# A change to a kernel

A Trainium2 kernel in Tile for eight cores. Each change is traced through the code before it is run; then its result is given, and at the end why.

## The inputs

From the reference program:

~~~python
kernel_name = 'mk_vit_tower_d1_tok_img512_r4_93eed6'
~~~

The reference program's inputs, by name, type and shape, before any split over the cores:

~~~text
x: bfloat16 [16, 3, 96, 96]
L0_tok_w: bfloat16 [128, 768]
L0_tok_b: bfloat16 [128]
L0_attn_w_q_u: bfloat16 [128, 512]
L0_attn_w_k_u: bfloat16 [128, 512]
L0_attn_w_v_u: bfloat16 [128, 512]
L0_attn_w_q_c: bfloat16 [128, 512]
L0_attn_w_k_c: bfloat16 [128, 512]
L0_attn_w_v_c: bfloat16 [128, 512]
L0_attn_w_out: bfloat16 [512, 128]
L0_ffn_Wg: bfloat16 [128, 8]
L0_ffn_W1: bfloat16 [8, 128, 512]
L0_ffn_b1: bfloat16 [8, 512]
L0_ffn_W2: bfloat16 [8, 512, 128]
L0_ffn_b2: bfloat16 [8, 128]
~~~

## The kernel

This version passes the check below.

~~~python
import concourse.bass as bass
from concourse import mybir
BF = mybir.dt.bfloat16
F32 = mybir.dt.float32
U32 = mybir.dt.uint32
ACT = mybir.ActivationFunctionType
ALU = mybir.AluOpType
AX = mybir.AxisListType
NEG = -1.0e30
EPS = 1e-5
EPS_HI = 0.0179443359375
EPS_LO = -5.5789947509765625e-05
def input_shard_spec():
    return {"x": (("core_a", "core_b", "hbm"), None, None, None)}
def kernel(tc, ins, outs):
    nc = tc.nc
    with (
        tc.sbuf_pool(name="sb", bufs=1) as sb,
        tc.psum_pool(name="ps", bufs=1) as ps,
        tc.manual_schedule(),
    ):
        _body(tc, nc, ins, outs, sb, ps)
def _body(tc, nc, ins, outs, sb, ps):
    x = ins["x"]
    out = outs[0]
    PE, DVE, AC, PL, SP = nc.tensor, nc.vector, nc.scalar, nc.gpsimd, nc.sync
    def f2(t):
        return t.rearrange("p a b -> p (a b)")
    def S(name, shape, dt=BF):
        return sb.tile(shape, dt, name=name)
    def P(name, shape, bank, dt=F32):
        return ps.tile(shape, dt, name=name, offset=bank * 2048)
    def mm(o, l, r, start, stop):
        PE.matmul(o, l, r, start=start, stop=stop, skip_group_check=True)
    w_sb = S("w_sb", [128, 2048])
    x_sb = S("x_sb", [128, 24, 96])
    wT = S("wT", [128, 16, 130])
    SP.dma_start(out=w_sb[:, 0:768], in_=ins["L0_tok_w"][:, :])
    xv = x[:, :, :, :].rearrange("b c (hp ph) w -> ph (b c hp) w", ph=16)
    ones1 = S("ones1", [128, 128])
    def fill_x(e, p0, p1, g, v):
        e.memset(x_sb[p0:p1, g:g + 6].rearrange("p a b -> p (a b)").bitcast(U32), v)
    PL.memset(ones1[:], 1.0)
    fill_x(DVE, 32, 64, 18, 0x3F803F80)
    DVE.memset(w_sb[:, 768:1016], 0.0)
    fill_x(DVE, 32, 64, 0, 0x3F803F80)
    fill_x(PL, 64, 128, 18, 0)
    fill_x(DVE, 64, 128, 0, 0)
    DVE.memset(w_sb[:, 1784:2048], 0.0)
    DVE.memset(wT[:, 7:16].rearrange("p a b -> p (a b)").bitcast(U32), 0)
    def load_x(e, c, g0, g1):
        e.dma_start(out=x_sb[16 * c:16 * c + 16, g0:g1, :], in_=xv[:, 6 * c + g0:6 * c + g1, :])
    load_x(AC, 0, 0, 24)
    load_x(SP, 1, 0, 24)
    load_x(SP, 2, 0, 6)
    load_x(PL, 2, 18, 24)
    PL.dma_start(out=w_sb[:, 768:769], in_=ins["L0_tok_b"][:].unsqueeze(1))
    AC.preload_act_table_set("natural_log_exp_and_others")
    wts = {}
    for nme in ["k_u", "q_u", "v_u", "q_c", "k_c", "w_out", "v_c"]:
        if nme == "w_out":
            wo = S("wo", [128, 4, 128])
            SP.dma_start(out=wo[:], in_=ins["L0_attn_w_out"][:, :].rearrange("(c p) e -> p c e", p=128))
            continue
        wts[nme] = S("w" + nme, [128, 512])
        SP.dma_start(out=wts[nme][:], in_=ins["L0_attn_w_" + nme][:, :])
    w1 = S("w1", [128, 8, 512])
    w2 = S("w2", [128, 32, 128])
    w1v = ins["L0_ffn_W1"][:, :, :].rearrange("e d f -> d e f")
    w2v = ins["L0_ffn_W2"][:, :, :].rearrange("e (fb f) d -> f (e fb) d", f=128)
    SP.dma_start(out=w1[:], in_=w1v)
    SP.dma_start(out=w2[:], in_=w2v)
    ident = S("ident", [128, 128])
    cmat = S("cmat", [128, 129])
    mq = S("mq", [128, 128])
    nid = S("nid", [128, 128])
    onesm = S("onesm", [128, 128])
    zero1 = S("zero1", [128, 1])
    maskc = S("maskc", [128, 4, 36])
    masks = S("masks", [128, 4, 36])
    maska = S("maska", [128, 36])
    maskr = S("maskr", [128, 36])
    a_t = S("a_t", [128, 8, 64])
    vuT = S("vuT", [128, 4, 2, 64])
    p_bds = [S(f"p_bd{i}", [128, 4, 72]) for i in range(2)]
    vT = S("vT", [128, 4, 2, 64])
    sq = S("sq", [128, 2, 64])
    b1t = S("b1t", [128, 128])
    b2t = S("b2t", [128, 128])
    two72 = S("two72", [128, 72])
    epst = S("epst", [128, 1], F32)
    wg = S("wg", [128, 8])
    mhalf = S("mhalf", [72, 1], F32)
    PL.memset(mhalf[:], -0.5)
    DVE.memset(zero1[:], 0.0)
    DVE.memset(cmat[:, 128:129], 1.0 / 128)
    DVE.memset(epst[:], EPS)
    DVE.memset(onesm[:], 1.0 / 128)
    DVE.memset(sq[:], 0.0)
    PL.affine_select(
        out=ident[:], in_=ones1[:], pattern=[[-1, 128]], compare_op=ALU.is_equal,
        fill=0.0, base=0, channel_multiplier=1,
    )
    PL.memset(b1t[:], 0.0)
    PL.dma_start(out=wg[:], in_=ins["L0_ffn_Wg"][:, :])
    PL.dma_start(out=b1t[0:32, :], in_=ins["L0_ffn_b1"][:, :].rearrange("e (fb f) -> (e fb) f", f=128))
    mrs = S("mrs", [128, 72])
    epsr = S("epsr", [128, 1])
    DVE.memset(mrs[:], 0.0)
    DVE.memset(epsr[:], 0.0)
    DVE.memset(epsr[0:1], EPS_HI)
    DVE.memset(epsr[32:33], EPS_LO)
    DVE.tensor_scalar(cmat[:, 0:128], ident[:], 1.0 / 128, None, ALU.subtract)
    for im in range(2):
        sl = slice(64 * im, 64 * im + 64)
        PL.affine_select(
            out=masks[sl], in_=zero1[sl].unsqueeze(1).broadcast_to([64, 4, 36]),
            pattern=[[0, 4], [-1, 36]], compare_op=ALU.is_gt, fill=NEG, base=0, channel_multiplier=1,
        )
    for im in range(2):
        sl = slice(64 * im, 64 * im + 64)
        PL.affine_select(
            out=maska[sl], in_=ones1[sl, 0:36], pattern=[[1, 36]], compare_op=ALU.is_ge,
            fill=0.0, base=0, channel_multiplier=-1,
        )
    for im in range(2):
        sl = slice(64 * im, 64 * im + 64)
        PL.affine_select(
            out=maskc[sl], in_=zero1[sl].unsqueeze(1).broadcast_to([64, 4, 36]),
            pattern=[[0, 4], [-1, 36]], compare_op=ALU.is_ge, fill=NEG, base=0, channel_multiplier=1,
        )
    PL.memset(b2t[:], 0.0)
    for t in p_bds:
        PL.memset(t[:], 0.0)
    PL.memset(two72[:], 2.0)
    PL.dma_start(out=b2t[0:8, :], in_=ins["L0_ffn_b2"][:, :])
    ndum = [0]
    def warm(n, bank):
        dm = P(f"dm{ndum[0]}", [128, 128], bank)
        ndum[0] += 1
        for _ in range(n):
            mm(dm[:], ones1[:], ones1[:], True, True)
    warm(21, 7)
    DVE.tensor_copy(w_sb[:, 1016:1784], w_sb[:, 0:768])
    DVE.memset(vuT[:], 0.0)
    def wv(q, n):
        return w_sb[:, q:q + 16 * n - 15:16]
    e0, e1 = AC.copy, DVE.tensor_copy
    pw = P("pwS", [64, 2, 129], 0)
    mm(pw[0:63, 0, :], wv(7, 63), cmat[:], True, True)
    mm(pw[0:63, 1, :], wv(15, 63), cmat[:], True, True)
    e0(wT[0:63, 7:16:8, 0:129], pw[0:63])
    for g, (a, b, c, d, ev) in enumerate([
        (1, 2, 9, 10, e1), (2, 4, 10, 12, e0), (4, 6, 12, 14, e1), (6, None, 14, 2, e0),
    ]):
        st = 1 if b else -6
        qs = range(a, b or -1, st)
        n = len(qs)
        pw = P(f"pwT{g}", [128, 2, 129], g + 1)
        for j, q in enumerate(qs):
            mm(pw[:, j, :], wv(q, 128), cmat[:], True, True)
        ev(wT[:, a:b:st, 0:129], pw[:, 0:n])
        ev(wT[0:64, c:d:st, 0:129], pw[64:128, 0:n])
    qord = [7, 15, 1, 9, 2, 3, 10, 11, 4, 5, 12, 13, 6, 0, 14, 8]
    x4 = x_sb[:, :, :].rearrange("p h (wp q) -> p q (h wp)", q=16)
    hT = P("hT", [128, 72], 6)
    def xs(q):
        return x4[0:128, q].rearrange("p (b t) -> p b t", t=36)[:, 0:4:3]
    for i, q in enumerate(qord):
        mm(hT[:].rearrange("p (b t) -> p b t", b=2), wT[0:128, q, 0:128], xs(q), i == 0, i == 15)
    hc = S("hc", [128, 72])
    sqv = sq[:, :, 0:36]
    AC.copy(hc[:], hT[:])
    AC.activation(sqv, hT[:].rearrange("p (a b) -> p a b", a=2), ACT.Square)
    hlo = S("hlo", [128, 72])
    DVE.memset(a_t[:], 0.0)
    DVE.memset(vT[:], 0.0)
    DVE.tensor_scalar(mq[:], ident[:], -0.25, None, ALU.mult)
    DVE.tensor_scalar(nid[:], ident[:], -1.0, None, ALU.mult)
    wgm = P("wgm", [128, 80], 3)
    mrp = wgm[0:1, 8:80]
    def mrow(i0, i1):
        for i in range(i0, i1):
            q = qord[i]
            mm(mrp.rearrange("p (b t) -> p b t", b=2), wT[0:128, q, 128:129], xs(q), i == 0, i == 15)
    pj = {}
    vb = P("vb", [128, 384], 4)
    varp = vb[:, 0:73]
    part = {"k_u": vb[:, 128:200], "v_u": vb[:, 256:328]}
    def proj(nme, bank):
        pt = P("p" + nme, [128, 4, 72], bank)
        for blk in range(4):
            o = part[nme][:] if blk == 0 and nme in part else pt[:, blk, :]
            mm(o, wts[nme][:, 128 * blk:128 * blk + 128], hc[:], True, True)
        pj[nme] = pt
    mrow(0, 8)
    proj("k_u", 0)
    mm(varp[:, 0:72], onesm[:], sqv, True, True)
    mm(varp[:, 72:73], sq[:].rearrange("p a b -> p (a b)"), onesm[:, 0:1], True, True)
    proj("v_u", 1)
    proj("q_c", 5)
    proj("q_u", 2)
    lnv = S("lnv", [128, 73], F32)
    rst = S("rst", [128, 73], F32)
    qk = {n: S("s" + n, [128, 4, 72]) for n in ["k_u", "q_u", "q_c", "k_c"]}
    AC.activation(qk["k_u"][:, 0], part["k_u"][:], ACT.Copy, scale=1.0 / 16)
    AC.activation(lnv[:], varp[:], ACT.Ln, bias=epst[:])
    AC.copy(vuT[:, 0, :, 0:36], part["v_u"][:].rearrange("p (b c) -> p b c", b=2))
    AC.activation(rst[:], lnv[:], ACT.Exp, scale=-0.5)
    rcol = rst[:, 72:73]
    rb = rst[:, 0:72].unsqueeze(1).broadcast_to([128, 4, 72])
    DVE.tensor_scalar(qk["k_u"][:, 1:4], pj["k_u"][:, 1:4], 1.0 / 16, None, ALU.mult)
    DVE.tensor_copy(vuT[:, 1:4, :, 0:36], pj["v_u"][:, 1:4].rearrange("p a (b c) -> p a b c", b=2))
    DVE.tensor_tensor(qk["q_c"][:], pj["q_c"][:], rb, ALU.mult)
    DVE.tensor_tensor(qk["q_u"][:], pj["q_u"][:], rb, ALU.mult)
    DVE.tensor_tensor(hlo[:], hT[:], hc[:], ALU.subtract)
    wgc = S("wgc", [128, 9])
    DVE.memset(wgc[:, 8:9], 0.0)
    wgp = wgm[:, 0:8]
    mrow(8, 16)
    mm(wgp, cmat[:, 0:128], wg[:], True, True)
    AC.preload_act_table_set("exp_and_others")
    PL.tensor_scalar(maskr[:], maska[:], rcol, None, ALU.mult)
    womn = S("womn", [128, 4])
    wt = wo
    n = 128
    while n > 16:
        n //= 2
        nx = S(f"wt{n}", [128, 4, n], F32)
        PL.tensor_tensor(nx[:], wt[:, :, 0:n], wt[:, :, n:2 * n], ALU.add)
        wt = nx
    def scores(p, hp, lname, rname, start):
        for hh in range(4):
            for im in range(2):
                mm(
                    p[64 * im:64 * im + 36, 36 * hh:36 * hh + 36],
                    qk[lname][64 * hp:64 * hp + 64, hh, 36 * im:36 * im + 36],
                    qk[rname][64 * hp:64 * hp + 64, hh, 36 * im:36 * im + 36],
                    start, True,
                )
    sg = P("sg", [128, 2, 512], 0)
    for hp in range(2):
        mm(sg[:, hp, 0:144], ident[:], f2(masks[:]), True, False)
    aps = []
    for hp, bank in ((0, 5), (1, 4)):
        a = P(f"ap{hp}", [128, 144], bank)
        for hh in range(4):
            for im in range(2):
                mm(
                    a[64 * im:64 * im + 64, 36 * hh:36 * hh + 36],
                    vuT[64 * hp:64 * hp + 64, hh, im],
                    qk["q_c"][64 * hp:64 * hp + 64, hh, 36 * im:36 * im + 36],
                    True, True,
                )
        aps.append(a)
    for hp in range(2):
        scores(sg[:, hp, :], hp, "k_u", "q_u", False)
    proj("k_c", 6)
    proj("v_c", 2)
    scp = [P(f"sc{hp}", [128, 144], (7, 0)[hp]) for hp in range(2)]
    def cmask(hp):
        for im in range(2):
            sl = slice(64 * hp, 64 * hp + 64)
            mm(scp[hp][64 * im:64 * im + 64], ident[sl, sl], f2(maskc[sl]), True, False)
    th = S("th", [128, 2, 4, 36])
    for hp in range(2):
        AC.activation(f2(th[:, hp]), sg[:, hp, 0:144], ACT.Tanh, scale=rcol)
    for hp in range(2):
        DVE.tensor_tensor(
            a_t[:, 4 * hp:4 * hp + 4, 0:36],
            aps[hp][:].rearrange("p (b c) -> p b c", b=4),
            maskr[:].unsqueeze(1).broadcast_to([128, 4, 36]),
            ALU.mult,
        )
    DVE.tensor_copy(wgc[:, 0:8], wgp)
    wos = S("wos", [128, 4], F32)
    DVE.tensor_tensor(qk["k_c"][:], pj["k_c"][:], rb, ALU.mult)
    DVE.tensor_reduce(wos[:], wt[:], AX.X, ALU.add)
    DVE.tensor_scalar(womn[:], wos[:], -1.0 / 128, None, ALU.mult)
    sus = []
    for hp, bank in ((0, 5), (1, 4)):
        su = P(f"su{hp}", [128, 4, 36], bank)
        sus.append(su)
    def s_u(hp, rhs, start):
        for hh in range(4):
            for im in range(2):
                sl = slice(64 * im, 64 * im + 64)
                mm(sus[hp][sl, hh, :], a_t[sl, 4 * hp + hh, :], rhs(sl, hh), start and hh == 0, not start)
    for hp in range(2):
        s_u(hp, lambda sl, hh: ones1[sl, 0:36], True)
        if hp:
            cmask(0)
        s_u(hp, lambda sl, hh: th[sl, hp, hh, :], False)
    cmask(1)
    for hp in range(2):
        scores(scp[hp], hp, "q_c", "k_c", False)
    t2 = S("t2", [128, 2, 144], F32)
    pv = pj["v_c"][:].rearrange("p a (b c) -> p a b c", b=2)
    AC.copy(vT[:, 0:2, :, 0:36], pv[:, 0:2])
    for hp in range(2):
        AC.activation(t2[:, hp], f2(sus[hp][:]), ACT.Tanh, scale=1.0 / 32)
    AC.copy(vT[:, 2:4, :, 0:36], pv[:, 2:4])
    AC.copy(mrs[0:1], mrp)
    vws = [S(f"vw{i}", [128, 4, 128]) for i in range(2)]
    def vhead(hp, hh):
        return vT[64 * hp:64 * hp + 64, hh].rearrange("p a b -> p (a b)")
    vwp0a = P("vwp0a", [128, 2, 128], 1)
    vwp1a = P("vwp1a", [128, 2, 128], 6)
    vwpt = [[vwp0a], [vwp1a]]
    def vwp(h0, h1):
        for mean in (False, True):
            for hh in range(h0, h1):
                for hp in range(2):
                    sl = slice(64 * hp, 64 * hp + 64)
                    o = vwpt[hp][hh // 2][:, hh % 2, :]
                    r = womn[sl, hh:hh + 1].broadcast_to([64, 128]) if mean else wo[sl, hh, :]
                    mm(o, vhead(hp, hh), r, not mean and hh % 2 == 0, mean)
    vwp(0, 2)
    AC.activation(vws[0][:, 0:2], vwp0a[:], ACT.Copy, scale=rcol)
    wotp = P("wotp", [128, 4, 128], 2)
    woT = S("woT", [128, 4, 128])
    def wo_t(h0, h1):
        for hh in range(h0, h1):
            mm(wotp[:, hh, :] if hh < 3 else gwp[:, 64:192], wo[:, hh, :], ident[:], True, True)
    u = S("u", [128, 2, 144])
    for hp in range(2):
        DVE.scalar_tensor_tensor(u[:, hp], t2[:, hp], 1.0, f2(sus[hp][:]), ALU.add, ALU.mult)
    gw = S("gw", [128, 68])
    b1c = gw[:, 0:32]
    wog = gw[:, 32:68].rearrange("p (e h) -> p h e", h=4)
    gwp = P("gwp", [128, 192], 4)
    for hp in range(2):
        mm(scp[hp][:], mq[:], u[:, hp], False, False)
        wo_t(*((0, 3), (3, 4))[hp])
    AC.copy(woT[:, 0:3], wotp[:, 0:3])
    m = S("m", [128, 2, 4])
    zv = [t[:].rearrange("p (h k) -> p h k", k=36) for t in scp]
    for hp in range(2):
        DVE.tensor_reduce(m[:, hp], zv[hp], AX.X, ALU.max)
    def sub_max(hp):
        mm(zv[hp], nid[:], m[:, hp].unsqueeze(2).broadcast_to([128, 4, 36]), False, True)
    DVE.tensor_scalar(gw[:, 64:68], wos[:], 1.0 / 128, None, ALU.mult)
    DVE.tensor_copy(woT[:, 3], gwp[:, 64:192])
    for hp in range(2):
        sub_max(hp)
    gwv = gwp[:, 32:64].rearrange("p (e h) -> p h e", h=4)
    vwp0b = P("vwp0b", [128, 2, 128], 1)
    vwp1b = P("vwp1b", [128, 2, 128], 5)
    vwpt[0].append(vwp0b)
    vwpt[1].append(vwp1b)
    vwp(2, 4)
    mm(gwp[:, 0:32], b1t[:], ident[:, 0:32], True, True)
    for hh in range(4):
        mm(gwv[:, hh, :], woT[:, hh, :], wgc[:, 0:8], True, True)
    vgpt = [P(f"vgp{hp}", [128, 36], (6, 2)[hp]) for hp in range(2)]
    vgps = [t[:, 0:36].rearrange("p (h e) -> p h e", e=9) for t in vgpt]
    vwg = S("vwg", [128, 8, 9])
    pe = S("pe", [128, 2, 36, 4])
    sm = S("sm", [128, 2, 4], F32)
    rs = S("rs", [128, 2, 4])
    pn = S("pn", [128, 2, 36, 4])
    for hp in range(2):
        AC.activation(pe[:, hp].rearrange("p k h -> p h k"), zv[hp], ACT.Exp, scale=0.125)
    AC.activation(vws[1][:, 0:2], vwp1a[:], ACT.Copy, scale=rcol)
    AC.copy(gw[:, 0:64], gwp[:, 0:64])
    accb = P("acc", [72, 384], 7)
    acc = accb[:, 0:129]
    def fill(n):
        for _ in range(n):
            mm(accb[:, 256:384], two72[:], ones1[:], False, False)
    mm(acc[:, 128:129], two72[:], epsr[:], True, True)
    mm(accb[:, 256:384], two72[:], ones1[:], True, False)
    mm(acc[:, 0:128], hc[:], ident[:], True, False)
    mm(acc[:, 0:128], hlo[:], ident[:], False, False)
    AC.activation(vws[1][:, 2:4], vwp1b[:], ACT.Copy, scale=rcol)
    AC.activation(vws[0][:, 2:4], vwp0b[:], ACT.Copy, scale=rcol)
    for hp in range(2):
        DVE.tensor_reduce(sm[:, hp], pe[:, hp].rearrange("p k h -> p h k"), AX.X, ALU.add)
    for hp in range(2):
        with nc.allow_low_precision(reason="softmax weights are rounded to bf16 next"):
            DVE.reciprocal(rs[:, hp], sm[:, hp])
    for hp in range(2):
        DVE.tensor_tensor(pn[:, hp], pe[:, hp], rs[:, hp].unsqueeze(1).broadcast_to([128, 36, 4]), ALU.mult)
    for _ in range(2):
        mm(accb[0:64, 256:384], two72[:, 0:64], ones1[:], False, False)
    for hp in range(2):
        p_bd = p_bds[hp]
        ptps = [P(f"ptp{hp}{im}", [128, 4, 36], ((4, 3), (5, 0))[hp][im]) for im in range(2)]
        for im in range(2):
            for hh in range(4):
                mm(ptps[im][64 * im:64 * im + 36, hh, :], pn[:, hp, :, hh],
                   ident[:, 64 * im:64 * im + 36], True, True)
        for h0 in (0, 2):
            DVE.tensor_copy(p_bd[0:36, h0:h0 + 2, 0:36], ptps[0][0:36, h0:h0 + 2])
            AC.copy(p_bd[64:100, h0:h0 + 2, 36:72], ptps[1][64:100, h0:h0 + 2])
    for hp in range(2):
        for hh in range(4):
            mm(vgps[hp][:, hh, :], vhead(hp, hh), wog[64 * hp:64 * hp + 64, hh, :], True, True)
    for hp in range(2):
        DVE.tensor_scalar(vwg[:, 4 * hp:4 * hp + 4], vgps[hp], rcol, None, ALU.mult)
    lg = P("lg", [72, 9], 1)
    mm(lg[:], hc[:], wgc[:], True, False)
    mm(lg[:, 8:9], mrs[:], ones1[:, 0:1], False, False)
    for h in range(8):
        mm(acc[:, 0:128], p_bds[h // 4][:, h % 4, :], vws[h // 4][:, h % 4, :], False, h == 7)
    for h in range(8):
        mm(lg[:], p_bds[h // 4][:, h % 4, :], vwg[:, h, :], False, h == 7)
    groups = [(1, 1, 3), (2, 2, 3), (4, 3, 3), (1, 1, 3), (2, 2, 3), (4, 2, 2), (6, 1, 1)]
    b0s = [sum(nb * per for _, nb, per in groups[:i]) for i in range(len(groups))]
    fps = {}
    def region(gi):
        bank, nb, per = groups[gi]
        fps[gi] = P(f"f{gi}", [128, nb, 512], bank)
    def bias(gi, ks=None):
        bank, nb, per = groups[gi]
        if ks is None:
            region(gi)
        for k in ks or range(nb):
            s0 = b0s[gi] + k * per
            mm(fps[gi][:, k, 0:144 * per], b1t[:], ident[:, s0:s0 + per].unsqueeze(2).broadcast_to([128, per, 144]), True, False)
    def lay_bias(gi, ks=None):
        bank, nb, per = groups[gi]
        region(gi)
        for k in ks or range(nb):
            s0 = b0s[gi] + k * per
            DVE.tensor_copy(
                fps[gi][:, k, 0:144 * per].rearrange("p (a b) -> p a b", a=per),
                b1c[:, s0:s0 + per].unsqueeze(2).broadcast_to([128, per, 144]),
            )
    ss = S("ss", [72, 1], F32)
    sq2 = S("sq2", [72, 129])
    rs2 = S("rs2", [72, 1], F32)
    h2s = S("h2s", [72, 128])
    mx8 = S("mx8", [72, 8], F32)
    df = S("df", [72, 1], F32)
    idf = S("idf", [72, 72])
    dgt = S("dgt", [72, 72])
    hsr = S("hsr", [72, 128])
    hsn = S("hsn", [72, 128])
    xT = S("xT", [128, 2, 72])
    AC.activation(sq2[:], acc, ACT.Square, scale=128 ** -0.5, accum_out=ss[:])
    PL.tensor_tensor(rs2[:], ss[:], mhalf[:], ALU.pow)
    for gi in (1, 2):
        bias(gi)
    AC.copy(h2s[:], acc[:, 0:128])
    DVE.max(mx8[:], lg[:, 0:8])
    DVE.tensor_tensor(df[:], mx8[:, 0:1], mx8[:, 1:2], ALU.subtract)
    mcol = S("mcol", [72, 1], F32)
    DVE.tensor_copy(mcol[:], lg[:, 8:9])
    DVE.tensor_scalar(idf[:], ident[0:72, 0:72], df[:], 0.5, ALU.mult, ALU.mult)
    AC.activation(dgt[:], idf[:], ACT.Tanh, scale=rs2[:])
    DVE.tensor_scalar(hsr[:], h2s[:], rs2[:], 0.5, ALU.mult, ALU.mult)
    DVE.tensor_scalar(hsn[:], h2s[:], rs2[:], -0.5, ALU.mult, ALU.mult)
    AC.preload_act_table_set("gelu_and_others")
    xTp = P("xTp", [128, 2, 72], 0)
    mm(xTp[:], hsr[:], ident[0:72, 0:72].unsqueeze(1).broadcast_to([72, 2, 72]), True, False)
    for i in range(2):
        mm(xTp[:, i], (hsr, hsn)[i][:], dgt[:], False, True)
    bias(0)
    DVE.tensor_copy(xT[:], xTp[:])
    mdg = S("mdg", [72, 72])
    DVE.tensor_scalar(mdg[:], ident[0:72, 0:72], mcol[:], None, ALU.mult)
    def ffn1(gi):
        bank, nb, per = groups[gi]
        for j in range(nb * per):
            blk = b0s[gi] + j
            mm(fps[gi][:, j // per, 144 * (j % per):144 * (j % per) + 144],
               w1[:, blk // 4, 128 * (blk % 4):128 * (blk % 4) + 128], f2(xT[:]), False, True)
    gs = {}
    gv = {}
    def gelu(gi):
        bank, nb, per = groups[gi]
        n = nb * per
        g = S(f"g{gi}", [128, n, 144])
        AC.activation(g[:].rearrange("p (a b) c -> p a (b c)", a=nb), fps[gi][:, :, 0:144 * per], ACT.Gelu)
        gv[gi] = g
    accT = P("accT", [128, 72], 0)
    def ffn2(gi, j0=0):
        bank, nb, per = groups[gi]
        n = nb * per
        for j in range(j0, n):
            blk = b0s[gi] + j
            if gi < 5:
                mm(accT[:], w2[:, blk, :], gs[gi, j], blk == 0, blk == b0s[5] - 1)
            else:
                mm(acc[:, 0:128], gs[gi, j], w2[:, blk, :], False, False)
    def gsum(gi, j0=0, j1=None):
        j1 = j1 or gv[gi].shape[1]
        t = S(f"gs{gi}_{j0}", [128, j1 - j0, 72])
        DVE.tensor_tensor(t[:], gv[gi][:, j0:j1, 0:72], gv[gi][:, j0:j1, 72:144], ALU.add)
        for j in range(j0, j1):
            gs[gi, j] = t[:, j - j0, :]
    def both(gi, j, last):
        for i in range(2):
            mm(acc[:, 0:128], gv[gi][:, j, 72 * i:72 * i + 72], w2[:, b0s[gi] + j, :], False, last and i == 1)
    for gi in range(3):
        ffn1(gi)
        gelu(gi)
    mm(acc[:, 0:128], mdg[:], ones1[0:72, :], False, False)
    mm(acc[:, 0:128], two72[:], b2t[:], False, False)
    lay_bias(3)
    gsum(0)
    ffn1(3)
    gelu(3)
    ffn2(0)
    gsum(1)
    bias(4)
    ffn1(4)
    gelu(4)
    ffn2(1)
    gsum(2, 0, 5)
    gsum(2, 5, 9)
    lay_bias(6)
    bias(5)
    ffn1(5)
    gelu(5)
    ffn2(2)
    ffn1(6)
    gelu(6)
    gsum(3)
    ffn2(3)
    for j in range(2):
        for i in range(2):
            mm(accT[:], w2[:, b0s[4] + j, :], gv[4][:, j, 72 * i:72 * i + 72], False, False)
    gsum(4, 2, 6)
    ffn2(4, 2)
    gsum(5, 1, 4)
    accS = S("accS", [128, 72])
    DVE.tensor_copy(accS[:], accT[:])
    both(5, 0, False)
    both(6, 0, False)
    for j in range(1, 4):
        mm(acc[:, 0:128], gs[5, j], w2[:, b0s[5] + j, :], False, False)
    mm(acc[:, 0:128], accS[:], ident[:], False, True)
    ob = S("ob", [72, 128])
    AC.copy(ob[:], acc[:, 0:128])
    every = S("every", [36, 8, 256])
    with tc.collective(replica_groups=[list(range(8))], shared_outs=[every[:]], sems=1) as cc:
        (recv,) = cc.sems
        inc = cc.remote_dma_broadcast_einops(
            every[:], ob[:], remote_sem=recv, repeat="R (q two) f -> S q R (two f)", sizes={"two": 2}
        )
        cc.wait_inc(recv, inc, acquire=[every[:]])
    SP.dma_start(out=out[:, :, :].flatten().rearrange("(r q f) -> q r f", r=8, q=36), in_=every[:])
~~~

## The check

Each version is built for the chip and then run in the instruction-level simulator with its race detector on. The run must end, and the outputs must be finite and agree with the reference within bounds. A version can fail by a data race, a semaphore race, a deadlock, NaN or inf, wrong values, a read of memory that it has not written, or a refusal by the build. The simulator fills memory that was never written with NaN and refuses most reads of bytes that still belong to an earlier tile. Tile gives a tile its slot at its first write; tiles of one tag take their slots in the order in which the code first writes them, while other ready work may be reordered; a deadlock over slots is found when the kernel is built. The race detector takes semaphore waits and drains, with what follows from them, as order. Queue order serves between TensorE's matmuls and transposes, except in the row-tile case below; on another engine it does not order a compute instruction's write after an earlier compute instruction's read, whatever the distance. It also counts as data races, when nothing orders them, two engines on one PSUM bank and 32-partition quadrant, reads included; two matmuls from different row tiles of one tiling mode into one bank and quadrant; and two Pool instructions in which different Q7 cores both read or both write the same 16 partitions, the cores being counted from each operand's start partition. A wait on an engine's compute instruction covers its earlier compute instructions. Most reads of SBUF or PSUM bytes last written under another tensor's name are refused, padding included.

## Change 1, to the kernel above

~~~diff
--- before.py
+++ after.py
@@ -186,7 +186,7 @@
     pj = {}
     vb = P("vb", [128, 384], 4)
     varp = vb[:, 0:73]
-    part = {"k_u": vb[:, 128:200], "v_u": vb[:, 256:328]}
+    part = {"k_u": P("pk0", [128, 72], 7)[:], "v_u": vb[:, 256:328]}
     def proj(nme, bank):
         pt = P("p" + nme, [128, 4, 72], bank)
         for blk in range(4):
~~~

### Trace

1. The diff has one hunk. `part["k_u"]` changes from columns 128:200 of `vb` (bank 4) to a new PSUM tile `pk0`, [128, 72] fp32, at offset 7*2048. `part["v_u"]` stays at `vb[:, 256:328]`. Bank 4 loses one writer and one reader and bank 7 gains one of each. No loop, semaphore or dtype is touched.

2. Shape and name. 72 fp32 columns are 288 bytes, inside one 2 KiB bank. `proj` builds names as `"p" + nme`: `pk_u`, `pv_u`, `pq_c`, `pq_u`, `pk_c`, `pv_c`. None is `pk0`, and no other `P(` call uses that name. The stored value is an AP, and `part[nme][:]` slices an AP again, just as it did when the entry was a slice of `vb`. The dict is built once, so one tile is made.

3. Who writes `pk0` before its read? In `proj("k_u", 0)`, blk 0 takes `o = part[nme][:]` and issues `mm(o, wts["k_u"][:, 0:128], hc[:], True, True)`. K is 128, M is 128 and N is 72, so every one of the 128 x 72 elements is written with start set. Blocks 1 to 3 go to `pt[:, 1..3]` in bank 0. The only reader is `AC.activation(qk["k_u"][:, 0], part["k_u"][:], ACT.Copy, scale=1.0 / 16)`, on exactly those bytes under that name. The DVE reader takes `pj["k_u"][:, 1:4]`, so the unwritten block 0 of bank 0 stays unread.

4. Who holds bank 7 earlier? `warm(21, 7)` makes `dm0`, [128, 128], written by 21 matmuls and never read. `pk0` is first written after them on the same engine. Both use full 128-row operands, so no different row tiles meet. The Trainium skill's PSUM page states that matmuls start and complete in program order, which settles this write after write. Could stale accumulation enter? The start flag clears the bits of the whole bank over four quadrants and overwrites; `dm0` is dead by then.

5. Who holds bank 7 next? `scp[0]` is `sc0` at bank 7, first written by `cmask(0)`, well after the scores. Is the ScalarE read of `pk0` ordered before that write? `sc0` occupies `pk0`'s bytes, so its first write depends on the release of `pk0`, which depends on all accessors, the `AC.activation` included; Tile emits that wait. There is also a data path: `scores(sg[:, hp, :], hp, "k_u", "q_u", False)` reads `qk["k_u"][:, 0]` on TensorE before `cmask(0)`, so TensorE has already waited for that activation to finish.

6. Could the new tenancy make a cycle? The activation needs only the blk 0 matmul, which needs `hc` and `wk_u`. It is the next ScalarE instruction with PSUM input after the `hT` square. `cmask(0)` comes later on TensorE than everything the activation needs. The chain `dm0`, `pk0`, `sc0`, `acc` runs forward only.

7. Bank conflicts in bank 7: between the `pk0` matmul and `cmask(0)`, do other instructions touch it? `proj("v_u", 1)`, `proj("q_c", 5)`, `proj("q_u", 2)`, `mrow` (bank 3), `sg` (banks 0 and 1), `ap0`/`ap1` (5 and 4), `pk_c` (6) and `pv_c` (2) do not. ScalarE reads bank 7 alone there.

8. Bank 4 after the removal. Writers in `vb` are now the two `varp` matmuls and the v_u blk 0 matmul, all single groups with start set and disjoint columns, so no open partial sum is cleared. Did the removed k_u read carry a wait that `lnv` relied on? `AC.activation(lnv[:], varp[:], ...)` reads after all three writes in program order, and Tile tracks deps per bank within a tensor, so it gets its own wait on TensorE, the v_u write included. Columns 128:200 of `vb` are now unwritten, but nothing reads them.

9. Bank 4's next tenant `ap1` follows the release of `vb`, which covers the `lnv` and `vuT` reads. That is unchanged except for one fewer accessor.

10. Later bank 7 reads: `zv[0]` covers 144 columns, all written by `cmask(0)` on both 64-partition halves. `acc` reads columns 0:129, written after `sc0`. No `pk0` byte is read through another name.

11. Values: the same product lands at another address and is scaled by 1/16 as before. The riskiest new access is the `cmask(0)` write over `pk0`; the `scores` read of `qk["k_u"]` ahead of it, with the tile release, closes it. No fault was found, and the forecast is a pass.

Verdict before the run: it passes the check (chance of passing: 95 in 100).

### Result

The version passed the check.

## Why change 1 passed

A near version deadlocked:

~~~text
concourse.bass_interp.DeadlockException: Deadlock detected!
Tile pk0_271 (needed by I-281, InstMatmult from kernel.py::34) is waiting for a slot of tag 'offset=12288 bytes=2048 bufs=1 align_bytes=32' of pool 'ps' (bufs=1); all of that tag's slots are held by hT_244.
If the tiles on a line above must be live at the same time, raise bufs= for their tag or give some of them another tag.
If tiles on the same bytes must be live at the same time, give one of them other bytes, for example with offset= or a larger ring window.
Core 0, ins I-282, InstMatmult from kernel.py::34 deadlocked waiting for instruction I-281, InstMatmult from kernel.py::34 to start in instruction I-282
[cut]
~~~

From that version to this one:

~~~diff
--- before.py
+++ after.py
@@ -187,5 +187,5 @@
     vb = P("vb", [128, 384], 4)
     varp = vb[:, 0:73]
-    part = {"k_u": P("pk0", [128, 72], 6)[:], "v_u": vb[:, 256:328]}
+    part = {"k_u": P("pk0", [128, 72], 7)[:], "v_u": vb[:, 256:328]}
     def proj(nme, bank):
         pt = P("p" + nme, [128, 4, 72], bank)
~~~

The new tile's first write waits until the earlier tenant of its bank is released, so the place to break is who still has to read that tenant. The rule comes from the message: `pk0` waits for a slot whose tag is held until release.

Bank 7's earlier tenant is `dm0`. It is touched only by the matmuls of `warm(21, 7)`, all before `proj("k_u", 0)` on TensorE, and nothing reads it. Its release therefore depends on nothing behind `pk0`. The next tenant, `sc0`, is first written by `cmask(0)`. By then the only reader of `pk0`, the `qk["k_u"][:, 0]` activation, has been needed by `scores(sg[:, hp, :], hp, "k_u", "q_u", False)`.

The near version puts `pk0` at offset=12288, bank 6, and the message says the slots are held by `hT_244`. There `DVE.tensor_tensor(hlo[:], hT[:], hc[:], ALU.subtract)` still has to read `hT`. On the queue of DVE it stands behind the reads of `pj["k_u"]` and the multiplies by `rb`. Those need the `k_u` and `varp` matmuls, which are queued on TensorE behind the blocked `pk0` write. The message names the holder; this loop through `hlo` is likely, read from the code. Choosing bank 7 removes it.

On a chip. No chip run of this version is shown, and a pass in the simulator leaves that open.

The trace in hindsight. Step 6 decided it, with step 4: `dm0` is "never read", so its release waits on no later instruction, and the chain of bank 7 "runs forward only". Step 9 miscounts: `vb` loses two accessors, the k_u blk 0 matmul and the activation that read it (step 1 has both), which changes nothing in the order. Step 11 puts the greatest risk at the `cmask(0)` write over `pk0`; the near run shows the sharper risk at the first write of `pk0`, on the earlier tenant's release, which steps 4 and 6 cover briefly. The pass settles the slot order in bank 7 and the orders of steps 5 and 8 in the simulator.

To carry over. When a PSUM tile is moved to another bank, list the remaining readers of that bank's earlier tile, and check that none of them waits on work queued behind the new tile's first write.
